# A change to a kernel

A Trainium2 kernel in raw Bass. Each change is traced through the code before it is run; then its result is given, and at the end why.

## The inputs

From the reference program:

~~~python
kernel_name = 'mk_cond_seq_d4_seqx_r4_2796f5'
~~~

The reference program's inputs, by name, type and shape:

~~~text
x: float32 [4, 512, 288]
cond_1152: float32 [4, 288]
L0_cond_w_adaln: float32 [288, 1728]
L0_cond_b_adaln: float32 [1728]
L0_cond_w_qkv: float32 [288, 864]
L0_cond_b_qkv: float32 [864]
L0_cond_w_proj: float32 [288, 288]
L0_cond_b_proj: float32 [288]
L0_cond_w_gate: float32 [288, 4]
L0_cond_w1: float32 [4, 288, 1152]
L0_cond_b1: float32 [4, 1152]
L0_cond_w2: float32 [4, 1152, 288]
L0_cond_b2: float32 [4, 288]
L1_cond_W_qkv: float32 [288, 864]
L1_cond_b_qkv: float32 [864]
L1_cond_W_proj: float32 [288, 288]
L1_cond_b_proj: float32 [288]
L1_cond_W_fc1: float32 [288, 1152]
L1_cond_b_fc1: float32 [1152]
L1_cond_W_fc2: float32 [1152, 288]
L1_cond_b_fc2: float32 [288]
L1_cond_W_ada: float32 [288, 1728]
L1_cond_b_ada: float32 [1728]
L2_cond_qkv_w: float32 [288, 864]
L2_cond_qkv_b: float32 [864]
L2_cond_proj_w: float32 [288, 288]
L2_cond_proj_b: float32 [288]
L2_cond_fc1_w: float32 [288, 1152]
L2_cond_fc1_b: float32 [1152]
L2_cond_fc2_w: float32 [1152, 288]
L2_cond_fc2_b: float32 [288]
L2_cond_ada_w: float32 [288, 1728]
L2_cond_ada_b: float32 [1728]
L3_cond_qkv_w: float32 [288, 864]
L3_cond_qkv_b: float32 [864]
L3_cond_out_w: float32 [288, 288]
L3_cond_out_b: float32 [288]
L3_cond_w1: float32 [288, 1152]
L3_cond_b1: float32 [1152]
L3_cond_w2: float32 [1152, 288]
L3_cond_b2: float32 [288]
L3_cond_ada_w: float32 [288, 1728]
L3_cond_ada_b: float32 [1728]
~~~

## The kernel

This version passes the check below. Parts that the changes do not touch are left out, as marked.

~~~python
import itertools
import numpy as np
import concourse.bass as bass
from concourse import mybir
from contextlib import ExitStack
F32 = mybir.dt.float32
F32R = mybir.dt.float32r
I32 = mybir.dt.int32
ALU = mybir.AluOpType
ACT = mybir.ActivationFunctionType
AX = mybir.AxisListType
B, T, C, H, D = 4, 512, 288, 16, 18
QT = T // 128
NI = 16
NE = 4
NCH = 9
V1 = D + 1
SCALE = float(D) ** -0.5
EPS = 1e-6
R2 = 98
BIG = float(2.0 ** 100)
NLT, NHT = 256 + C, 256 + C + 128
NSC = 3 * NHT
PE_NS = {"fc1": 1650, "fc2": 400, "proj": 930, "v": 930, "v2": 930, "qk": 1650, "turnx": 500, "turno": 500,
         "s1": 230, "s2": 450, "av": 230, "no": 500, "rows": 350, "qk2": 1650, "s1b": 1700, "s2b": 3000, "av2": 2500, "no2": 500, "rt": 3100}
MID_NS = (3500, 800, 600)
S1_0_NS = (0, 2500, 4000)
S1_NS = (5000, 400, 3000)
MID_AT = (6000, 11000)
QK_LAND = 12000
STK_LAND = 16000
ST_LAND = 14000
SP_JOBS = 3
BG = 3
HELD = 3
TURN_AT = 2
LEAD = 6
W_MID = 4
DEFER = 1
LAG = 2
RING_0 = (0, 1, 2, 3, 4, 5)
RING_A = (0, 1, 7)
RING_B = (0, 1, 4, 5)
RING_B2 = (4, 0, 5, 1)
RING_A2 = (0, 1, 2, 3, 4, 5, 6, 7)
QK_TILES = [(0, 7, 0, 0, 7 * D), (0, 7, 1, C + 2 * D, 7 * D), (7, 14, 0, 7 * D, 7 * D),
            (7, 14, 1, C + 9 * D, 7 * D), (14, 16, None, 14 * D, 4 * D)]
QK_COLS = [(0, 0, C), (C + 14 * D, C, 2 * D), (C, C + 2 * D, 14 * D)]
PIECES = [(0, e, s) for i in range(4) for e in range(NE) for s in range(3)]
PIECES += [(L, 0, s) for L in range(1, 4) for s in range(3)]
def r(ap):
    return ap.bitcast(F32R)
def view(ap, part, free, dims):
    step = ap.ap[0][0]
    return bass.AP(ap.tensor, ap.offset + part * step + free,
                   [[s * step if isp else s, n] for s, n, isp in dims])
class Waits:
    def __init__(self, e):
        self.e, self.most = e, {}
    def wait_ge(self, sem, count):
        if count > self.most.get(id(sem), 0):
            self.most[id(sem)] = count
            self.e.wait_ge(sem, count)
def plan(full, s_av, s_tn, s_fc2, s_qw):
    steps = []
    pe = [0]
    def put(*a):
        steps.append(a)
        pe[0] += PE_NS.get(a[0], 0)
# ... lines 70 to 72 left out
    def later(what, step, *a):
        rest[what] = (step, a)
    def next_hf():
        f = hf_n[0] % 2
        hf_n[0] += 1
        settle(("HF", f))
        return f
    def settle(what):
        if what in rest:
            step, a = rest.pop(what)
            step(*a)
    def bank(k):
        settle(k)
        fills[k] += 1
        if in_pair[k]:
            other[k, fills[k] - 1] = (k - 1, in_pair[k])
        return (k, fills[k] - 1)
    def pair(k):
        settle(k)
        settle(k + 1)
        fills[k] += 1
        if fills[k + 1]:
            other[k, fills[k] - 1] = (k + 1, fills[k + 1])
        in_pair[k + 1] = fills[k]
        return (k, fills[k] - 1)
    ring_of, ring_n = [RING_0], [0]
    def ring():
        ring_n[0] += 1
        return bank(ring_of[0][ring_n[0] % len(ring_of[0])])
    def rest_of_ring():
        now = ring_of[0]
        return tuple(now[(ring_n[0] + 1 + k) % len(now)] for k in range(len(now)))
# ... lines 105 to 126 left out
    def own(k):
        return jobs[k][0] == "f" or k < SP_JOBS
    def ahead():
        k = len(landed)
        if k >= len(jobs) or k >= n_st[0] + 2:
            return
        which = (own(k), k % 2)
        st_fill[which] += 16 * n_loads[jobs[k][0]]
        landed[k] = st_fill[which]
        put("st", jobs[k], k, left.get(k - 2))
        st_at[k] = pe[0]
    def stage(key):
        k = n_st[0]
        assert jobs[k] == key, (jobs[k], key)
        if k not in landed:
            ahead()
        n_st[0] += 1
        return k
    def arrive(key):
        k = n_st[0]
        if k not in landed:
            ahead()
        while not forced[0] and pe[0] < st_at[k] + ST_LAND:
            yield
    w_ready, w_free = {}, {}
    def split(key, dst):
        yield from arrive(key)
        k = stage(key)
        m = n_split[0]
        n_split[0] += 1
        put("split", key, k, landed[k], m, w_free.get(dst))
        yield
        put("fix", key, k, m)
        left[k] = ("split", m + 1)
        w_ready[key] = m + 1
        yield
        ahead()
        yield
    n_f, f_at, b2_free = [0], [0], {}
    def prep_f():
        n_ = n_f[0]
        k, x = n_ // 3, n_ % 3
        if k >= len(PIECES):
            return
        n_f[0] += 1
        if n_ % NCH == 0:
            put("b2in", k, n_ // NCH)
        if x == 0:
            yield from arrive(("f", k))
            f_at[0] = stage(("f", k))
        at, m = f_at[0], n_split[0]
        n_split[0] += 1
        put("split", ("f", n_), at, landed[at], m, w_free.get(("F", n_ % NCH)))
        yield
        yield
        yield
        put("fix", ("f", n_), at, m)
        w_ready["f", n_] = m + 1
        yield
        if x == 2:
            left[at] = ("split", m + 1)
            ahead()
            yield
        if n_ % NCH == 0:
            put("b2", n_ // NCH, b2_free.get(n_ // NCH % 2))
            yield
    gr_ready, mf_ready = {}, {}
    def ada(L):
        for j in range(3):
            yield from arrive(("ada", L, j))
            k = stage(("ada", L, j))
            for u in range(2):
                bk = ring()
                put("ada", L, j, u, k, landed[k], bk)
                if 2 * j + u in (2, 5):
                    gr_ready[L, (2 * j + u) // 3] = bk
                else:
                    mf_ready[L, (2 * j + u) // 3] = bk
                yield
            left[k] = ("full", bk)
            ahead()
            yield
    n_norm, n_turn, n_turn2, n_res = [0], [0], [0], [0, 0]
    hf_n, hf_free, hh_n, hh_free = [0], [None] * 2, [0], [None] * 3
    a_ready, a_free = [None, None], [None, None]
    norm_of, last_res = {}, [(0, 0)] * B
    n_xn, slot_free, in_ot = [0], [0, 0], {}
    def stats(i, slot):
        for q in range(QT):
            put("bn", i, q, last_res[i % 4], slot)
            yield
        for it in range(3):
            put("rs", it, slot, slot_free[slot])
            yield
        put("nb", slot)
        n_norm[0] += 1
    def normed(i, slot, m, turned=None):
        put("xn", i, slot, m, vw[0], turned)
        in_ot[n_xn[0]] = turned is not None
        norm_of[i] = n_xn[0]
        n_xn[0] += 1
        slot_free[slot] = 4 * n_xn[0]
    def norm(i):
        slot = 1
        yield from stats(i, slot)
        normed(i, slot, n_norm[0])
        yield
    def stats_ahead(i):
        yield from stats(i, 0)
        stats_of[i] = n_norm[0]
        yield
# ... lines 238 to 258 left out
    def turn_o(slot):
        for c in range(3):
            bk = ring()
            put("turno", c, slot, o_ready[0], bk, n_o[0], a_free[slot])
            n_o[0] += 1
            later(bk[0], put, "turno_lo", c, slot, bk, n_o[0])
            a_ready[slot] = ("free", bk)
            o_turned[0] = bk
            yield
            settle(bk[0])
# ... lines 269 to 272 left out
    def qk_in(i, p0, p1, grp, outs):
        qk_n[grp] += 12 * 16
        qk_at[i, grp] = pe[0]
        put("qkin", i, p0, p1, grp, outs, s2_done[3 if i == 12 else p1 // 2 - 1])
    at_end = (0,)
    def proj_qk2(i):
        for t in range(5):
            bk = ring()
            f = next_hf()
            put("qk2", i, t, bk, f, hf_free[f], a_ready[i % 2], w_ready["q", 2], qkd_free[i % 2])
            qw[f] += 16 if t < 4 else 32
            hf_free[f] = (s_qw[f], qw[f])
            yield
    stk_at = {}
    def stack(i):
        put("stk2", i, tuple(qw), s2_done[3])
        for u in range(2):
            qk_n[u] += 4 * 16 + (6 * 16 if i == 8 else 0)
        qkd_free[i % 2] = tuple(qk_n)
        stk_at[i] = pe[0]
# ... lines 293 to 328 left out
    def proj_v(i):
        for q in range(QT):
            bk = bank(2 + q)
            put("v", i, q, bk, a_ready[i % 2], w_ready["v", i // 4], v_done[0])
            v_ready[q] = bk
        a_free[i % 2] = bk
        w_free["q"] = w_free["v"] = bk
    m_n, m2_wait, mrow = [0] * 4, [None], {}
    hurry, stream, at_now = [False], [], [-1]
    def s1_step():
        while stream and next(stream[0], "end") == "end":
            stream.pop(0)
    def s1_stream():
        while stream:
            s1_step()
            yield
    def s1_steps(i):
        def rows(g, last):
            bk = ring()
            put("rows", i, g, bk, last, m2_wait[0])
            m_n[g] += 4 * 16
            m2_wait[0] = (g, m_n[g])
            mrow[g] = m_n[g]
            s1_at[0] = (i, g)
# ... lines 353 to 388 left out
        def s2(st):
            g, kt = st // 4, st % 4
            exps[st] = []
            for x in range(2):
                bk = pair(4 - 2 * x)
                put("s2", i, st, x, bk, mrow[g], pb_free[st % 3])
                exps[st].append(bk)
            for _ in range(2 if i == 0 else 1):
                s1_step()
            if kt == 3:
                s2_done[g] = bk
                s2_at[0] = (i, g)
# ... lines 401 to 413 left out
        def norm_o(g):
            bk = ring()
            put("no", i, g, acc[g], bk)
            os_free[0] = bk
            return bk
# ... lines 419 to 487 left out
            v_done[0] = bks[1]
            for half in range(2):
                put("os", i, u, bks[half], os_free[0])
                yield
                turned = ring()
                put("no2", i, half, u, bks[half], turned, pb_free[2] if half + u == 0 else None)
                os_free[0] = turned
                yield
        for sub in range(2):
            sw[sub] += 16
            put("scr", i, sub, turned)
        n_otr[0] += 1
        o_ready[0] = ("landed", n_otr[0])
        if i == 11:
            put("vt1", v_done[0])
        put("otr", i, tuple(sw), n_otr[0], n_o[0], n_turn[0])
        pb_free[2] = ("sw", tuple(sw))
        yield
    gb_ready, gb_free = [0, 0], [None, None]
    def gates(i, g):
        put("gates", i, g, gr_ready[i // 4, g], gb_free[g])
        gb_ready[g] += 16
    def residual(i, q, bk, g, e_=None):
        own = int(g == 0 and i >= 4)
        put("resmid" if own else "res", i, q, bk, g, gb_ready[g], n_res[own], e_)
        n_res[own] += 1
        last_res[i % 4] = (own, n_res[own])
        gb_free[g] = bk
    def project(i, q):
        bk = ring()
        a = (i + 1) % 2
        put("proj", i, q, bk, a_ready[a], w_ready["p", i // 4])
        a_free[a] = bk
        w_free["p"] = bk
        return bk
    n_cw, cw_free = [0], [None, None]
    def route(i):
        bk = ring()
        put("rt", i, bk, a_ready[(i + 1) % 2], w_ready["wg",])
        yield
        put("rt0", i)
# ... lines 529 to 538 left out
    def step_bg(n):
        while n > 0 and bg:
            if next(bg[0], "end") == "end":
                bg.pop(0)
            else:
                n -= 1
    def finish_bg(n):
        forced[0] = True
        step_bg(n)
        forced[0] = False
    def background():
        while True:
            step_bg(1)
            yield
    back = background()
    n_fc, n_f1, n_f2 = [0], [0], [0]
    def ffn_steps(i, experts=None):
        L = i // 4
# ... lines 557 to 559 left out
        base = n_fc[0]
        tiles = [(e_, half, j, n_first + NCH * e_ + j)
                 for e_ in experts or range(NE if L == 0 else 1) for half in range(2) for j in range(NCH)]
        nu = len(tiles) // 2
        acc, hid = [None] * 2, {}
# ... lines 565 to 578 left out
        def fc2(x, parts, more):
            u, hb = hid[x]
            for s_ in parts:
                e_, half, j, n_ = tiles[2 * x + s_]
                for t in range(2):
                    if j == 0:
                        acc[t] = bank(2 + t)
                    put("fc2", i, j, n_, t, acc[t], hb, u, s_)
                    if j == NCH - 1:
                        residual(i, 2 * half + t, acc[t], 1, e_ if L == 0 else None)
                        if L == 0:
                            cw_free[i % 2] = acc[t]
                if j == NCH - 1:
                    done = (full[3], acc[1][1] + 1)
                else:
                    n_f2[0] += 1
                    done = (s_fc2, n_f2[0])
                if half and last_use:
                    w_free["F", j] = done
                    if j == NCH - 1:
                        b2_free[(n_ // NCH) % 2] = done
                    bg.append(prep_f())
                if s_:
                    n_fc[0] = base + x + 1
                    hh_free[u] = done
                if more:
                    step_bg(BG)
                yield
        wait_lo = None
        for x in range(nu + LAG):
            first = x >= LAG and tiles[2 * (x - LAG)][1] != tiles[2 * (x - LAG) + 1][1]
            if first:
                yield from fc2(x - LAG, (0,), x < nu)
            new = fc1(x) if x < nu else None
            settle(wait_lo)
            wait_lo = new
            if x == nu - 1:
                last_fc1[0] = i
# ... lines 617 to 627 left out
    def drain(gen):
        for _ in gen:
            pass
    def weave(main, sides):
        last = [pe[0] + start for _, _, start in sides]
        for _ in main:
            for n, (side, gap, _) in enumerate(sides):
                if pe[0] >= last[n]:
                    next(side, None)
                    last[n] = pe[0] + gap
    last_fc1, turned_early, rows_turned = [-1], set(), set()
    def pre(i):
        if i not in turned_early:
            yield from turn_x(norm_of[i], i % 2, i // 4, 0, i % 4)
        yield from proj_qk2(i) if i // 4 == 2 else proj_qk(i)
    def mid(i):
        L, b = i // 4, i % 4
# ... lines 645 to 656 left out
        for _ in range(1 if L == 2 or early else W_MID):
# ... lines 658 to 685 left out
    for _ in range(3):
# ... lines 687 to 694 left out
    for _ in range(3):
# ... lines 696 to 701 left out
    for i in range(NI + 1):
        L, b = i // 4, i % 4
# ... lines 704 to 754 left out
        kind = 0 if i - 1 < 4 else 2 if (i + 1) // 4 == 2 else 1
        if i == 0:
            weave(itertools.takewhile(lambda _: not rows_turned, m), ((side, S1_0_NS[0], 0), (back, 0, 0)))
            gates(0, 1)
            ring_of[0] = RING_B
            weave(ffn_steps(0, (0,)), ((m, 0, 0), (side, S1_0_NS[1], 0)))
# ... lines 761 to 769 left out
def build(nc, x_in, cond, layers, gate_w, out):
    ctx = ExitStack()
    with ctx:
        def sb(name, shape):
            return ctx.enter_context(nc.sbuf_tensor(name, shape, F32))
        def sem(name):
            return ctx.enter_context(nc.semaphore(name))
        X = sb("X", [128, B * QT, C])
        A = [sb(f"A{n}", [128, 5, T]) for n in range(2)]
        WQ = sb("WQ", [128, 3, 2 * C])
        WQL = sb("WQL", [128, 2, 2 * C])
        WV = sb("WV", [128, 3, C])
        WVL = sb("WVL", [128, 2, C])
        WP = sb("WP", [128, 3, C])
        WPL = sb("WPL", [128, 2, C])
        FH = sb("FH", [128, NCH * NHT])
        FL = sb("FL", [128, NCH * NLT])
        ST = [sb(f"ST{n}", [128, NSC]) for n in range(2)]
        B2 = [sb(f"B2{n}", [128, C]) for n in range(2)]
        B2S = sb("B2S", [2, C])
        HF = [sb(f"HF{n}", [128, T]) for n in range(2)]
        HH = [sb(f"HH{n}", [128, 2, T]) for n in range(3)]
        QS = sb("QS", [128, 8, T])
        KS = sb("KS", [128, 8, T])
        VT = sb("VT", [128, QT, H * V1 + 13])
        PB = [sb(f"PB{n}", [128, 4, T]) for n in range(3)]
        OT = sb("OT", [128, QT, C])
        XN = sb("XN", [128, QT, C])
        TD = sb("TD", [128, C])
        TM = [sb(f"TM{n}", [128, C]) for n in range(2)]
        GB = sb("GB", [128, 2, C])
        GR = sb("GR", [36, 2, C])
        MF = [sb(f"MF{n}", [128, 4, 3, 4]) for n in range(2)]
        ID = sb("ID", [128, 128])
        ON = sb("ON", [128, 128])
        CT = sb("CT", [128, 3, 4])
        SL = sb("SL", [128, 3, 4])
        BN = sb("BN", [128, 2, QT, 6])
        MV = sb("MV", [128, 2, QT, 2])
        RS = sb("RS", [128, 2, QT])
        NB = sb("NB", [128, 2, QT])
        VV = sb("VV", [128, 2, 2, QT])
        OS = sb("OS", [128, T])
        MX = [sb(f"MX{n}", [128, 16]) for n in range(2)]
        M2 = sb("M2", [128, 2, 128])
        RD = [sb(f"RD{n}", [128, 16]) for n in range(2)]
        WG = sb("WG", [128, 3, 4])
        WGL = sb("WGL", [128, 2, 4])
        GL = sb("GL", [128, QT, 4])
        GK = sb("GK", [128, QT, 4])
        GC = sb("GC", [128, QT, 4])
        GE = sb("GE", [128, QT, 4])
        CW = [sb(f"CW{n}", [128, QT, 4]) for n in range(2)]
        GM = sb("GM", [128, QT])
        GS = sb("GS", [128, QT])
        PSA = ctx.enter_context(nc.psum_tensor("PSA", [128, 8 * 512], F32))
        PS = [PSA[:, n * 512:(n + 1) * 512] for n in range(8)]
        qkd = nc.dram_tensor("qkd", [2, 2, 2 * C, T], F32, kind="Internal").ap()
        vtd = nc.dram_tensor("vtd", [T, C], F32, kind="Internal").ap()
        msk = nc.dram_tensor("msk", [2, 4, 128], F32, kind="Internal").ap()
        scr = nc.dram_tensor("scr", [B, H * T * D], F32, kind="Internal").ap()
        full = [sem(f"bank{k}_full") for k in range(8)]
        free = [sem(f"bank{k}_read") for k in range(8)]
        s_init = sem("pool_constants_set")
        s_ramp = sem("pool_chain")
        s_x = [sem(f"x{b}_landed") for b in range(B)]
        s_c = sem("cond_landed")
# ... lines 837 to 841 left out
        s_wfix = sem("weights_tail_written")
        s_b2i = sem("b2_landed")
        s_b2 = sem("b2_split")
        s_stat = sem("norm_stats_written")
        s_xn = sem("norm_rows_written")
        s_tn = sem("turned_chunk_written")
        s_tn2 = sem("turned_chunk_high_written")
        s_ahi = sem("turned_output_high_written")
        s_qh = sem("qk_high_written")
        s_qw = [sem(f"qk_out{n}_landed") for n in range(3)]
        s_qk = [sem(f"qk_in{n}_landed") for n in range(3)]
        s_m = [sem(f"max_rows{g}_landed") for g in range(4)]
        s_m2 = sem("max_rows_split")
        s_av = sem("av_step_done")
        s_res = sem("residual_added")
        s_resmid = sem("middle_residual_added")
        s_gb = [sem(f"gate_rows{g}_landed") for g in range(2)]
        s_gelu = sem("hidden_written")
        s_fc2 = sem("fc2_tile_done")
        s_own = sem("dve_chain")
        s_msk = sem("mask_stored")
        s_vt1 = sem("vt_set_to_one")
        s_vw = sem("v_rows_landed")
        s_vr = sem("v_stack_landed")
        s_sw = [sem(f"scr{n}_landed") for n in range(2)]
        s_otr = sem("attention_rows_landed")
        s_gl = sem("gate_logits_ready")
        s_ge = sem("gate_exp_written")
        s_cw = sem("gate_weights_written")
        s_out = sem("out_landed")
        steps, other = plan(full, s_av, s_tn, s_fc2, s_qw)
        pbf = [PB[n][:, :, :].rearrange("p a n -> p (a n)") for n in range(3)]
        VF = VT[:, :, :].rearrange("p a n -> p (a n)")
        x_v = x_in.rearrange("b (q p) c -> b p q c", p=128)
        o_v = out.rearrange("b (q p) c -> b p q c", p=128)
        def flat(ap):
            return ap[:, :, :].rearrange("p a n -> p (a n)")
        def w_loads(w, bias, c0, ncol, o0, o1, o2):
            def two(s):
                return view(s[:, :], 0, o0, [(1, 128, True), (o1 - o0, 2, False), (1, ncol, False)])
            return [
                (two, w[0:256, c0:c0 + ncol].rearrange("(a p) n -> p a n", a=2)),
                (lambda s: s[0:96, o2:o2 + ncol],
                 w[256:288, c0:c0 + ncol].unsqueeze(0).to_broadcast([3, 32, ncol])),
                (lambda s: s[96:98, o2:o2 + ncol],
                 bias[:, c0:c0 + ncol].to_broadcast([2, ncol])),
            ]
        def loads_of(key):
            kind = key[0]
            if kind == "wg":
                return [
                    (lambda s: s[:, 0:8].rearrange("p (a n) -> p a n", a=2),
                     gate_w[0:256, :].rearrange("(a p) n -> p a n", a=2)),
                    (lambda s: s[0:96, 8:12], gate_w[256:288, :].unsqueeze(0).to_broadcast([3, 32, 4])),
                ]
            if kind == "f":
                L, e_, s_ = PIECES[key[1]]
                w = layers[L]
                w1, b1, c0 = w["w1"][e_], w["b1"][e_], s_ * 384
                def part(p0, p1, f0, n):
                    return lambda t: view(t[:, :], p0, f0, [(1, p1 - p0, True), (NHT, 3, False), (1, n, False)])
# ... lines 903 to 927 left out
        def split_of(key):
            if key[0] == "q":
                return flat(WQ), flat(WQL), 0, 6 * C, 4 * C, (4 * C, 2 * C)
            if key[0] == "v":
                return flat(WV), flat(WVL), 0, 3 * C, 2 * C, (2 * C, C)
            if key[0] == "p":
                return flat(WP), flat(WPL), 0, 3 * C, 2 * C, (2 * C, C)
            if key[0] == "wg":
                return flat(WG), flat(WGL), 0, 12, 8, (8, 4)
            j = key[1] % NCH
            return (FH[:, j * NHT:(j + 1) * NHT], FL[:, j * NLT:(j + 1) * NLT], key[1] % 3 * NHT, NHT, NLT,
                    (NLT, 128))
        def terms(a, wh, wl, wlast, rows=R2):
            return [(a[:, 0, :], wh[0]), (a[:, 1, :], wh[1]), (a[:, 2, :], wh[0]), (a[:, 3, :], wh[1]),
                    (a[:, 0, :], wl[0]), (a[:, 1, :], wl[1]), (a[0:rows, 4, :], wlast[0:rows])]
        def cols(t_, i, qt, rows, j):
            return view(t_[:, :, :], 32 * qt, i % 2 * H * 128 + j, [(1, rows, True), (32, 64, False)])
        def sp_program(e):
# ... lines 946 to 952 left out
            for kind, *a in steps:
# ... lines 954 to 971 left out
                elif kind == "qk_lo":
# ... lines 973 to 979 left out
                    for f0, row0, nrow in parts:
                        e.dma_start(qkd[i % 2, :, f0:f0 + nrow, :].rearrange("c f n -> f c n"),
                                    HH[u][row0:row0 + nrow, :, :]).then_inc(s_qw[u], 16)
                elif kind == "qk2":
                    i, t, (bk, n), f, _, _, _, old = a
# ... lines 985 to 1061 left out
                elif kind == "rows2":
                    i, u, _, _ = a
                    w.wait_ge(s_m2, 2 * (i - 8) + u + 1)
                    for qt in (2 * u, 2 * u + 1):
                        for half in range(2):
                            e.dma_start(view(QS[:, :, :], 32 * qt + D + 4, i % 2 * H * 128 + 16 * half,
                                             [(1, 1, True), (32, 64, False), (1, 16, False)]),
                                        M2[64 * half:64 * half + 64, 0, qt * 16:qt * 16 + 16]).then_inc(s_m[u], 16)
                elif kind == "scr":
                    i, sub, (bk, n) = a
                    w.wait_ge(free[bk], n + 1)
                    e.dma_start(scr[i % 4, :].rearrange("(k r z e) -> z k r e", k=64, r=4, z=2)[sub],
                                pbf[2][64 * sub:64 * sub + 64, 0:1152].rearrange("p (r e) -> p r e", r=4)
                                ).then_inc(s_sw[sub], 16)
                elif kind == "otr":
                    i, outs, n, turned, turned_x = a
                    w.wait_ge(s_sw[0], outs[0])
                    w.wait_ge(s_sw[1], outs[1])
                    w.wait_ge(s_ahi, turned)
                    w.wait_ge(s_tn, turned_x)
                    e.dma_start(OT[:, :, 0:C], scr[i % 4, :].rearrange("(q p c) -> p q c", p=128, c=C)
                                ).then_inc(s_otr, 16)
                elif kind == "gates":
                    i, g, gr, old = a
                    w.wait_ge(free[gr[0]], gr[1] + 1)
                    if old is not None:
                        w.wait_ge(free[old[0]], old[1] + 1)
                    e.dma_start(GB[:, g, :], view(GR[:, :, :], 32 * (i // 4 % 2) + i % 4, g * C,
                                                  [(1, 1, True), (0, 128, False), (1, C, False)])).then_inc(s_gb[g], 16)
                elif kind == "out":
                    b, need = a
                    w.wait_ge(s_res, need)
                    e.dma_start(o_v[b], X[:, b * QT:(b + 1) * QT, :]).then_inc(s_out, 16)
                    last_out += 16
            w.wait_ge(s_out, last_out)
        def pool_program(e):
            w = Waits(e)
            ramp = 0
            e.memset(CT[:, :, :], 0.0).then_inc(s_init, 1)
            e.memset(SL[:, :, :], 1.0).then_inc(s_init, 1)
            for n in range(2):
                e.memset(ST[n][:, :], 0.0).then_inc(s_init, 1)
            e.memset(ID[:, :], 0.0).then_inc(s_init, 1)
            w.wait_ge(s_init, 5)
            e.affine_select(out=ID[:, :], in_=ID[:, :], compare_op=ALU.not_equal, fill=1.0, base=0,
                            pattern=[[-1, 128]], channel_multiplier=1).then_inc(s_init, 1)
            e.memset(ON[:, :], 0.0).then_inc(s_init, 1)
            for n in range(2):
                e.memset(A[n][:, 4, :], 1.0).then_inc(s_init, 1)
            e.memset(KS[:, :, :], 1.0).then_inc(s_init, 1)
            e.memset(VT[:, :, :], 1.0).then_inc(s_init, 1)
            for n, (v0, v1) in enumerate(((0.0, 1.0), (-BIG, 0.0))):
                e.memset(TM[n][0:4, 0:128], v0).then_inc(s_init, 1)
                w.wait_ge(s_init, 12 + 2 * n)
                e.affine_select(
                    out=TM[n][0:4, 0:128].rearrange("p (s j) -> p s j", s=4),
# ... lines 1118 to 1121 left out
            for n in range(2):
                e.memset(B2[n][:, :], 0.0).then_inc(s_init, 1)
            for kind, *a in steps:
                if kind == "st" and a[0][0] != "f" and a[1] >= SP_JOBS:
                    key, k, left = a
                    if left is None:
                        w.wait_ge(s_init, 4)
                    elif left[0] == "full":
                        w.wait_ge(full[left[1][0]], left[1][1] + 1)
                    else:
                        w.wait_ge(s_wlo, left[1])
                        w.wait_ge(s_wfix, left[1])
                    for dst, src in loads_of(key):
                        e.dma_start(dst(ST[k % 2]), src).then_inc(s_st[k % 2], 16)
                elif kind == "b2in":
                    k, kk = a
                    w.wait_ge(s_b2, kk)
                    L, e_, _ = PIECES[k]
                    e.dma_start(B2S[:, :], layers[L]["b2"][e_].to_broadcast([2, C])).then_inc(s_b2i, 16)
                elif kind == "b2":
                    kk, old = a
                    u = kk % 2
                    w.wait_ge(s_b2i, 16 * (kk + 1))
                    w.wait_ge(s_init, 18)
                    if old is not None:
                        w.wait_ge(*old)
                    e.tensor_copy(r(B2[u][0:2, :]), B2S[:, :]).then_inc(s_ramp, 1)
                    ramp += 1
                    w.wait_ge(s_ramp, ramp)
                    e.tensor_tensor(r(B2[u][0:2, :]), B2S[:, :], B2[u][0:2, :], ALU.subtract).then_inc(s_ramp, 1)
                    ramp += 1
                    w.wait_ge(s_ramp, ramp)
                    e.tensor_copy(r(B2[u][0:1, :]), B2S[0:1, :]).then_inc(s_b2, 1)
                elif kind == "res":
                    i, q, (bk, n), _, _, m, _ = a
                    b = i % 4
                    w.wait_ge(free[bk], n + 1)
                    e.tensor_tensor(X[:, b * QT + q, :], X[:, b * QT + q, :], TM[m % 2][:, :],
                                    ALU.add).then_inc(s_res, 1)
                elif kind == "vt1":
                    done, = a
                    w.wait_ge(full[done[0]], done[1] + 1)
                    e.memset(VT[:, :, :], 1.0).then_inc(s_vt1, 1)
        def act_program(e):
            w = Waits(e)
            w.wait_ge(s_init, 2)
            w.wait_ge(s_c, 48)
            e.activation(SL[:, 0:2, :], CT[:, 0:2, :], ACT.Silu).then_inc(s_sl, 1)
            e.activation(SL[0:32, 2, :], CT[0:32, 2, :], ACT.Silu).then_inc(s_sl, 1)
            for kind, *a in steps:
                if kind == "xn":
                    i, slot, m, stored, turned = a
                    b = i % 4
                    rows = XN
                    if turned is None:
# ... lines 1177 to 1181 left out
                    for q in range(QT):
                        e.activation(rows[:, q, :], X[:, b * QT + q, :], ACT.Identity,
                                     bias=NB[:, slot, q:q + 1], scale=RS[:, slot, q:q + 1]).then_inc(s_xn, 1)
                elif kind == "turnx":
                    c, slot, m, (bk, n), L, b, f, mf, _, old, _ = a
# ... lines 1187 to 1191 left out
                    e.activation(HF[f][0:np_, :], PS[bk][0:np_, :], ACT.Identity,
                                 scale=MF[L % 2][0:np_, 1, c, b:b + 1],
                                 bias=MF[L % 2][0:np_, 0, c, b:b + 1]).then_inc(free[bk], 1)
                elif kind == "turnx2":
                    c, slot, m, (bk, n), L, b, mf, old, _ = a
# ... lines 1197 to 1207 left out
                    e.activation(PS[bk][0:np_, :], PS[bk][0:np_, :], ACT.Identity,
                                 scale=MF[L % 2][0:np_, 3, c, b:b + 1],
                                 bias=MF[L % 2][0:np_, 2, c, b:b + 1]).then_inc(s_tn2, 1)
                elif kind == "turno":
                    c, slot, _, (bk, n), x, old = a
# ... lines 1213 to 1219 left out
                elif kind == "qk":
                    i, t, (bk, n), u, x, old, _, _, _ = a
                    M = QK_TILES[t][4]
                    if old is not None:
                        w.wait_ge(*old)
                    w.wait_ge(full[bk], n + 1)
                    e.copy(r(HH[u][0:M, 0, :]), PS[bk][0:M, :]).then_inc(s_qh, 1)
                elif kind == "qk2":
                    i, t, (bk, n), f, old, _, _, _ = a
                    M = QK_TILES[t][4]
# ... lines 1230 to 1291 left out
        def dve_program(e):
# ... lines 1293 to 1295 left out
            for kind, *a in steps:
                if kind == "fix":
# ... lines 1298 to 1300 left out
                    e.tensor_tensor(r(hi[64:R2 - 1, f0:f0 + nf]), ST[k % 2][64:R2 - 1, s0 + f0:s0 + f0 + nf],
                                    hi[64:R2 - 1, f0:f0 + nf], ALU.subtract).then_inc(s_wfix, 1)
                    e.tensor_tensor(r(lo), ST[k % 2][:, s0:s0 + nl], hi[:, 0:nl], ALU.subtract).then_inc(s_wlo, 1)
                elif kind == "ada":
                    L, j, u, k, _, (bk, n) = a
# ... lines 1306 to 1310 left out
                    else:
# ... lines 1312 to 1315 left out
                        e.tensor_scalar(MF[L % 2][0:32, vi, 2:3, :], PS[bk][0:32, 8:12].rearrange("p (c b) -> p c b", b=4),
                                        add, None, ALU.add).then_inc(free[bk], 1)
                elif kind == "bn":
                    i, q, need, slot = a
# ... lines 1320 to 1327 left out
                elif kind == "rs":
                    it, slot, old = a
                    if it == 0:
                        w.wait_ge(s_own, own)
                        w.wait_ge(s_xn, old)
                        e.tensor_scalar(VV[:, slot, 0, :], MV[:, slot, :, 1], EPS, None, ALU.add).then_inc(s_own, 1)
                        own += 1
                        w.wait_ge(s_own, own)
# ... lines 1336 to 1339 left out
                        e.tensor_scalar(RS[:, slot, :].bitcast(I32), VV[:, slot, 1, :].bitcast(I32),
                                        -1.0, float(0x5f3759df), ALU.mult, ALU.add).then_inc(s_own, 1)
                        own += 1
                    w.wait_ge(s_own, own)
                    e.tensor_tensor(VV[:, slot, 1, :], RS[:, slot, :], RS[:, slot, :], ALU.mult).then_inc(s_own, 1)
                    own += 1
                    w.wait_ge(s_own, own)
# ... lines 1347 to 1349 left out
                    w.wait_ge(s_own, own)
                    e.scalar_tensor_tensor(RS[:, slot, :], VV[:, slot, 1, :], 1.5, RS[:, slot, :], ALU.add, ALU.mult).then_inc(s_own, 1)
                    own += 1
                elif kind == "nb":
                    slot, = a
                    w.wait_ge(s_own, own)
                    e.scalar_tensor_tensor(NB[:, slot, :], MV[:, slot, :, 0], -1.0, RS[:, slot, :], ALU.mult, ALU.mult).then_inc(s_stat, 1)
                elif kind == "turnx_lo":
                    c, slot, (bk, n), f, old = a
# ... lines 1359 to 1368 left out
                    if c < 2:
                        e.tensor_tensor(r(A[slot][:, 2 + c, :]), HF[f][:, :], A[slot][:, c, :],
                                        ALU.subtract).then_inc(s_tn, 1)
                    else:
                        e.tensor_tensor(r(A[slot][32:64, 4, :]), HF[f][0:32, :], A[slot][0:32, 4, :],
                                        ALU.subtract).then_inc(s_tn, 1)
                elif kind == "turnx2_lo":
                    c, slot, (bk, n), written = a
                    w.wait_ge(s_tn2, written)
                    if c < 2:
                        e.tensor_tensor(r(A[slot][:, 2 + c, :]), PS[bk][:, :], A[slot][:, c, :],
                                        ALU.subtract).then_inc(free[bk], 1)
                    else:
                        e.tensor_tensor(r(A[slot][32:64, 4, :]), PS[bk][0:32, :], A[slot][0:32, 4, :],
                                        ALU.subtract).then_inc(free[bk], 1)
                elif kind == "turno_lo":
                    c, slot, (bk, n), x = a
                    w.wait_ge(s_ahi, x)
                    if c < 2:
                        e.tensor_tensor(r(A[slot][:, 2 + c, :]), PS[bk][:, :], A[slot][:, c, :],
                                        ALU.subtract).then_inc(free[bk], 1)
                    else:
                        e.tensor_tensor(r(A[slot][32:64, 4, :]), PS[bk][0:32, :], A[slot][0:32, 4, :],
                                        ALU.subtract).then_inc(free[bk], 1)
                elif kind == "qk_lo":
                    i, t, (bk, n), u, x, _ = a
                    M = QK_TILES[t][4]
                    w.wait_ge(s_qh, x)
                    e.tensor_tensor(r(HH[u][0:M, 1, :]), PS[bk][0:M, :], HH[u][0:M, 0, :],
                                    ALU.subtract).then_inc(free[bk], 1)
                elif kind == "s1_max":
                    p, q, x, (bk, n) = a
# ... lines 1401 to 1403 left out
                elif kind == "rows":
# ... lines 1405 to 1407 left out
                    w.wait_ge(full[bk], n + 1)
                    e.tensor_scalar(r(M2[0:16, 0, :]), PS[bk][0:16, 0:128], -1.0, None, ALU.mult).then_inc(s_own, 1)
                    own += 1
                    w.wait_ge(s_own, own)
                    e.scalar_tensor_tensor(r(M2[0:16, 1, :]), PS[bk][0:16, 0:128], -1.0, M2[0:16, 0, :],
                                           ALU.mult, ALU.subtract).then_inc(free[bk], 1)
                elif kind == "no":
                    i, g, _, (bk, n) = a
# ... lines 1416 to 1421 left out
                    e.tensor_tensor(
                        OT[:, :, 72 * g:72 * g + 72].rearrange("p q (h d) -> p q h d", d=D), v[:, :, :, 0:D],
                        view(RD[x][:, :], 0, 0, [(1, 128, True), (4, 4, False), (1, 4, False), (0, D, False)]),
                        ALU.mult).then_inc(free[bk], 1)
                elif kind == "s1b_max":
                    i, qt, st, (bk, n), old = a
# ... lines 1428 to 1432 left out
                elif kind == "rows2":
# ... lines 1434 to 1436 left out
                    for bk, n in maxima:
                        w.wait_ge(free[bk], n + 1)
                    e.tensor_scalar(M2[:, 0, cs], OS[:, cs], -1.0, None, ALU.mult).then_inc(s_m2, 1)
                elif kind == "no2":
                    i, half, u, _, (bk, n), old = a
# ... lines 1442 to 1457 left out
                elif kind == "res":
# ... lines 1459 to 1461 left out
                    if i == 0:
                        w.wait_ge(s_msk, 32)
                    w.wait_ge(s_gb[g], gb)
                    if e_ is not None:
                        w.wait_ge(s_cw, i + 1)
                    w.wait_ge(full[bk], n + 1)
                    e.scalar_tensor_tensor(TM[m % 2][:, :], PS[bk][:, 0:C],
                                           1.0 if e_ is None else CW[i % 2][:, q, e_:e_ + 1],
                                           GB[:, g, :], ALU.mult, ALU.mult).then_inc(free[bk], 1)
                elif kind == "resmid":
                    i, q, (bk, n), g, gb, m, _ = a
                    x = X[:, i % 4 * QT + q, :]
                    if m:
                        w.wait_ge(s_resmid, m)
                    w.wait_ge(s_gb[g], gb)
                    w.wait_ge(full[bk], n + 1)
                    e.tensor_tensor(TD[:, :], PS[bk][:, 0:C], GB[:, g, :], ALU.mult).then_inc(free[bk], 1)
                    w.wait_ge(free[bk], n + 1)
                    e.tensor_tensor(x, x, TD[:, :], ALU.add).then_inc(s_resmid, 1)
                elif kind == "rt":
                    i, (bk, n), _, _ = a
# ... lines 1483 to 1489 left out
                elif kind == "rtk":
                    i, j = a
                    for lo, hi, op in ((j + 1, 4, ALU.is_ge), (0, j, ALU.is_gt)):
# ... lines 1493 to 1498 left out
                        w.wait_ge(s_own, own)
                        e.tensor_tensor(GK[:, :, lo:hi], GK[:, :, lo:hi], GC[:, :, lo:hi], ALU.add).then_inc(s_own, 1)
                        own += 1
                elif kind == "rte":
# ... lines 1503 to 1509 left out
                    e.tensor_tensor(GL[:, :, :], GL[:, :, :],
                                    view(GM[:, :], 0, 0, [(1, 128, True), (1, QT, False), (0, 4, False)]),
                                    ALU.subtract).then_inc(s_gl, 1)
                elif kind == "rtw":
                    i, m, old = a
                    w.wait_ge(s_ge, m + 1)
                    e.tensor_tensor(GE[:, :, :], GE[:, :, :], GK[:, :, :], ALU.mult).then_inc(s_own, 1)
                    own += 1
                    w.wait_ge(s_own, own)
# ... lines 1519 to 1526 left out
                    e.tensor_tensor(CW[i % 2][:, :, :], GE[:, :, :],
                                    view(GM[:, :], 0, 0, [(1, 128, True), (1, QT, False), (0, 4, False)]),
                                    ALU.mult).then_inc(s_cw, 1)
                elif kind == "hid":
                    (bk, n), written, u = a
                    w.wait_ge(s_gelu, written)
                    e.tensor_tensor(r(HH[u][:, 1, :]), PS[bk][:, :], HH[u][:, 0, :],
                                    ALU.subtract).then_inc(free[bk], 1)
        def pe_program(e):
            w = Waits(e)
            def may_fill(bk, n):
                if n:
                    w.wait_ge(free[bk], n)
                if (bk, n) in other:
                    w.wait_ge(free[other[bk, n][0]], other[bk, n][1])
            def a_wait(ready):
                if ready[0] == "tn":
                    w.wait_ge(s_tn, ready[1])
                else:
                    w.wait_ge(free[ready[1][0]], ready[1][1] + 1)
            def token_rows(a, wh, wl, wlast, q, bk):
                tt = terms(a, wh, wl, wlast)
                for n, (x_, w_) in enumerate(tt):
                    m = e.matmul(PS[bk][:, 0:C], r(x_[:, q * 128:(q + 1) * 128]), r(w_),
                                 start=(n == 0), stop=(n == 6))
                return m
            for kind, *a in steps:
# ... lines 1554 to 1574 left out
                elif kind in ("turnx", "turnx2"):
# ... lines 1576 to 1579 left out
                    for q in range(QT):
                        w.wait_ge(s_xn, 4 * m + q + 1)
                        if c < 2:
                            t = e.transpose(PS[bk][:, q * 128:(q + 1) * 128], rows[:, q, c * 128:(c + 1) * 128], ID[:, :])
# ... lines 1584 to 1725 left out
                elif kind == "proj":
# ... lines 1727 to 1729 left out
                    w.wait_ge(s_wfix, wm)
                    may_fill(bk, n)
                    token_rows(A[(i + 1) % 2], [WP[:, 0, :], WP[:, 1, :]], [WPL[:, 0, :], WPL[:, 1, :]],
                               WP[:, 2, :], q, bk).then_inc(full[bk], 1)
                elif kind == "rt":
# ... lines 1735 to 1738 left out
                    w.wait_ge(s_wfix, wm)
                    may_fill(bk, n)
                    for q in range(QT):
                        for z, (x_, w_) in enumerate(tt):
                            m = e.matmul(PS[bk][:, 4 * q:4 * q + 4], r(x_[:, q * 128:(q + 1) * 128]), r(w_),
                                         start=(z == 0), stop=(z == 6))
                    m.then_inc(full[bk], 1)
                elif kind == "fc1":
                    i, two, (bk, n), ready, wm, _, _ = a
                    a_wait(ready)
                    w.wait_ge(s_whi, max(wm))
                    may_fill(bk, n)
                    for s_, (_, half, j, _) in enumerate(two):
                        wh = [FH[:, j * NHT + c * 128:j * NHT + c * 128 + 128] for c in range(2)]
                        wl = [FL[:, j * NLT + c * 128:j * NLT + c * 128 + 128] for c in range(2)]
                        wlast = FH[:, j * NHT + NLT:(j + 1) * NHT]
                        for z, (x_, w_) in enumerate(terms(A[(i + 1) % 2], wh, wl, wlast)):
                            if z == 4:
                                w.wait_ge(s_wlo, wm[s_])
                                w.wait_ge(s_wfix, wm[s_])
                            m = e.matmul(PS[bk][:, s_ * 256:(s_ + 1) * 256], r(w_),
                                         r(x_[:, half * 256:(half + 1) * 256]), start=(z == 0), stop=(z == 6))
                    m.then_inc(full[bk], 1)
                elif kind == "fc2":
                    i, j, n_, t, (bk, n), (hb, hn), u, s_ = a
                    wh = FH[:, j * NHT + 256:j * NHT + NLT]
                    wl = FL[:, j * NLT + 256:(j + 1) * NLT]
                    tk = slice(s_ * 256 + t * 128, s_ * 256 + t * 128 + 128)
                    w.wait_ge(free[hb], hn + 1)
                    if j == 0:
                        w.wait_ge(s_init, 18)
                        w.wait_ge(s_b2, n_ // NCH + 1)
                        may_fill(bk, n)
                        e.matmul(PS[bk][:, 0:C], r(ON[:, :]), r(B2[(n_ // NCH) % 2][:, :]), start=True, stop=False)
                    for z, (c, w_) in enumerate(((0, wh), (1, wh), (0, wl))):
                        m = e.matmul(PS[bk][:, 0:C], r(HH[u][:, c, tk]), r(w_), start=False,
                                     stop=(j == NCH - 1 and z == 2))
                    if j == NCH - 1:
                        m.then_inc(full[bk], 1)
                    elif t == 1:
                        m.then_inc(s_fc2, 1)
        block = ctx.enter_context(nc.Block())
        block.sync(sp_program)
        block.gpsimd(pool_program)
        block.scalar(act_program)
        block.vector(dve_program)
        block.tensor(pe_program)
_NAMES = [
    ("L0_cond_", ["w_adaln", "b_adaln", "w_qkv", "b_qkv", "w_proj", "b_proj", "w1", "b1", "w2", "b2"]),
    ("L1_cond_", ["W_ada", "b_ada", "W_qkv", "b_qkv", "W_proj", "b_proj", "W_fc1", "b_fc1", "W_fc2", "b_fc2"]),
    ("L2_cond_", ["ada_w", "ada_b", "qkv_w", "qkv_b", "proj_w", "proj_b", "fc1_w", "fc1_b", "fc2_w", "fc2_b"]),
    ("L3_cond_", ["ada_w", "ada_b", "qkv_w", "qkv_b", "out_w", "out_b", "w1", "b1", "w2", "b2"]),
]
def kernel(**inputs):
    import concourse.bacc as bacc
    from concourse.bass_utils import run_bass_kernel_spmd as run
    nc = bacc.Bacc("TRN2", target_bir_lowering=False, num_devices=1, dynamic_dma_scratch_size=1024)
    arrays = {}
    def arg(name):
        a = np.ascontiguousarray(inputs[name])
        arrays["in_" + name] = a
        return nc.dram_tensor("in_" + name, a.shape, mybir.dt.from_np(a.dtype), kind="ExternalInput").ap()
    def row(ap):
        return ap.rearrange("(a n) -> a n", a=1)
    x, cond = arg("x"), arg("cond_1152")
    layers = []
    for n, (pre, names) in enumerate(_NAMES):
        a = [arg(pre + s) for s in names]
        if n == 0:
            w1 = [a[6][e] for e in range(NE)]
            b1 = [a[7][e:e + 1, :] for e in range(NE)]
            w2 = [a[8][e] for e in range(NE)]
            b2 = [a[9][e:e + 1, :] for e in range(NE)]
        else:
            w1, b1, w2, b2 = [a[6]], [row(a[7])], [a[8]], [row(a[9])]
# ... lines 1814 to 1816 left out
    out = nc.dram_tensor("out_0", (B, T, C), F32, kind="ExternalOutput").ap()
# ... lines 1818 to 1821 left out
~~~

## The check

Each version is built for the chip and then run in the instruction-level simulator with its race detector on. The run must end, and the outputs must be finite and agree with the reference within bounds. A version can fail by a data race, a semaphore race, a deadlock, NaN or inf, wrong values, a read of memory that it has not written, or a refusal by the build. The simulator fills memory that was never written with NaN and refuses most reads of bytes that still belong to an earlier tile.

## Change 1, to the kernel above

~~~diff
--- before.py
+++ after.py
@@ -169,7 +169,7 @@
         if k >= len(PIECES):
             return
         n_f[0] += 1
-        if n_ % NCH == 0:
+        if n_ % NCH == 0 and PIECES[k][0] == 0:
             put("b2in", k, n_ // NCH)
         if x == 0:
             yield from arrive(("f", k))
@@ -187,8 +187,11 @@
             left[at] = ("split", m + 1)
             ahead()
             yield
-        if n_ % NCH == 0:
+        if n_ % NCH == 0 and PIECES[k][0] == 0:
             put("b2", n_ // NCH, b2_free.get(n_ // NCH % 2))
+            yield
+        elif n_ % NCH == 0:
+            put("b2row", k, n_ // NCH, b2_free.get(n_ // NCH % 2))
             yield
     gr_ready, mf_ready = {}, {}
     def ada(L):
@@ -503,10 +506,13 @@
         put("otr", i, tuple(sw), n_otr[0], n_o[0], n_turn[0])
         pb_free[2] = ("sw", tuple(sw))
         yield
-    gb_ready, gb_free = [0, 0], [None, None]
+    gb_ready, gb_free, n_bias = [0, 0], [None, None], [0]
     def gates(i, g):
-        put("gates", i, g, gr_ready[i // 4, g], gb_free[g])
+        put("gates", i, g, gr_ready[i // 4, g], gb_free[g], n_bias[0] if g else 0)
         gb_ready[g] += 16
+        if g and i >= 4:
+            put("bias", i, 4 * NE + i // 4 - 1, gb_ready[1], 4 * (norm_of[i] + 1))
+            n_bias[0] += 1
     def residual(i, q, bk, g, e_=None):
         own = int(g == 0 and i >= 4)
         put("resmid" if own else "res", i, q, bk, g, gb_ready[g], n_res[own], e_)
@@ -595,7 +601,7 @@
                     done = (s_fc2, n_f2[0])
                 if half and last_use:
                     w_free["F", j] = done
-                    if j == NCH - 1:
+                    if j == NCH - 1 and L == 0:
                         b2_free[(n_ // NCH) % 2] = done
                     bg.append(prep_f())
                 if s_:
@@ -796,6 +802,7 @@
         OT = sb("OT", [128, QT, C])
         XN = sb("XN", [128, QT, C])
         TD = sb("TD", [128, C])
+        TB = sb("TB", [128, C])
         TM = [sb(f"TM{n}", [128, C]) for n in range(2)]
         GB = sb("GB", [128, 2, C])
         GR = sb("GR", [36, 2, C])
@@ -857,6 +864,7 @@
         s_resmid = sem("middle_residual_added")
         s_gb = [sem(f"gate_rows{g}_landed") for g in range(2)]
         s_gelu = sem("hidden_written")
+        s_bias = sem("bias_gated")
         s_fc2 = sem("fc2_tile_done")
         s_own = sem("dve_chain")
         s_msk = sem("mask_stored")
@@ -1082,8 +1090,9 @@
                     e.dma_start(OT[:, :, 0:C], scr[i % 4, :].rearrange("(q p c) -> p q c", p=128, c=C)
                                 ).then_inc(s_otr, 16)
                 elif kind == "gates":
-                    i, g, gr, old = a
+                    i, g, gr, old, biased = a
                     w.wait_ge(free[gr[0]], gr[1] + 1)
+                    w.wait_ge(s_bias, biased)
                     if old is not None:
                         w.wait_ge(free[old[0]], old[1] + 1)
                     e.dma_start(GB[:, g, :], view(GR[:, :, :], 32 * (i // 4 % 2) + i % 4, g * C,
@@ -1096,7 +1105,7 @@
             w.wait_ge(s_out, last_out)
         def pool_program(e):
             w = Waits(e)
-            ramp = 0
+            ramp, biases = 0, 0
             e.memset(CT[:, :, :], 0.0).then_inc(s_init, 1)
             e.memset(SL[:, :, :], 1.0).then_inc(s_init, 1)
             for n in range(2):
@@ -1152,9 +1161,31 @@
                     ramp += 1
                     w.wait_ge(s_ramp, ramp)
                     e.tensor_copy(r(B2[u][0:1, :]), B2S[0:1, :]).then_inc(s_b2, 1)
+                elif kind == "b2row":
+                    k, kk, old = a
+                    w.wait_ge(s_b2, 4 * NE)
+                    w.wait_ge(s_ramp, ramp)
+                    if old is not None:
+                        w.wait_ge(*old)
+                    L, e_, _ = PIECES[k]
+                    e.dma_start(B2[kk % 2][:, :], layers[L]["b2"][e_].to_broadcast([128, C])).then_inc(s_b2i, 16)
+                elif kind == "bias":
+                    i, kk, gb, normed = a
+                    b = i % 4
+                    w.wait_ge(s_b2i, 16 * (kk + 1))
+                    w.wait_ge(s_gb[1], gb)
+                    w.wait_ge(s_xn, normed)
+                    w.wait_ge(s_ramp, ramp)
+                    e.tensor_tensor(TB[:, :], GB[:, 1, :], B2[kk % 2][:, :], ALU.mult).then_inc(s_bias, 1)
+                    biases += 1
+                    w.wait_ge(s_bias, biases)
+                    for q in range(QT):
+                        e.tensor_tensor(X[:, b * QT + q, :], X[:, b * QT + q, :], TB[:, :], ALU.add).then_inc(s_ramp, 1)
+                        ramp += 1
                 elif kind == "res":
                     i, q, (bk, n), _, _, m, _ = a
                     b = i % 4
+                    w.wait_ge(s_ramp, ramp)
                     w.wait_ge(free[bk], n + 1)
                     e.tensor_tensor(X[:, b * QT + q, :], X[:, b * QT + q, :], TM[m % 2][:, :],
                                     ALU.add).then_inc(s_res, 1)
@@ -1766,12 +1797,13 @@
                     tk = slice(s_ * 256 + t * 128, s_ * 256 + t * 128 + 128)
                     w.wait_ge(free[hb], hn + 1)
                     if j == 0:
+                        may_fill(bk, n)
+                    if j == 0 and i < 4:
                         w.wait_ge(s_init, 18)
                         w.wait_ge(s_b2, n_ // NCH + 1)
-                        may_fill(bk, n)
                         e.matmul(PS[bk][:, 0:C], r(ON[:, :]), r(B2[(n_ // NCH) % 2][:, :]), start=True, stop=False)
                     for z, (c, w_) in enumerate(((0, wh), (1, wh), (0, wl))):
-                        m = e.matmul(PS[bk][:, 0:C], r(HH[u][:, c, tk]), r(w_), start=False,
+                        m = e.matmul(PS[bk][:, 0:C], r(HH[u][:, c, tk]), r(w_), start=(i >= 4 and j == 0 and z == 0),
                                      stop=(j == NCH - 1 and z == 2))
                     if j == NCH - 1:
                         m.then_inc(full[bk], 1)
~~~

### Trace

1. The hunks in order.
- `prep_f`: `b2in` and `b2` are kept for layer 0 pieces only. Later layers emit `b2row`, which touches `B2`, `s_b2i`, `s_b2` and `s_ramp`.
- `gates`: takes a fifth field, the bias count. With g=1 and i>=4 it is followed by `bias`.
- `ffn_steps`: `b2_free` is recorded only for L == 0.
- Allocations: `TB` [128, 288] and the semaphore `s_bias`.
- `sp_program`: `gates` waits on `s_bias`.
- `pool_program`: new `b2row` and `bias` branches, and a `s_ramp` wait in `res`.
- `pe_program`: `may_fill` moves up, the bias matmul runs only for i < 4, and `start` is computed.

2. Set numbers. `PIECES` has 4·4·3 = 48 layer 0 entries and then 9 more. With three tiles per piece, n_ runs 0..170. Sets n_//9 are 0..15 for layer 0, and 16, 17, 18 for layers 1, 2, 3. `4 * NE + i // 4 - 1` gives 16 for i=4..7, 17 for i=8..11 and 18 for i=12..15. The slots are B2[0], B2[1], B2[0], and `b2row` writes the same kk % 2. The indices agree.

3. Counts on `s_b2i`. Sixteen `b2in` loads give 256. The three `b2row` loads bring it to 272, 288 and 304. `bias` waits for 16·17=272, 288 and 304. Could set 17's load fill the count that bias 4 waits for, as the Trainium skill warns for two DMAs in flight on one semaphore? The set 17 load is queued by `prep_f` after the last use of layer 1 weights, at i=7. Pool has by then passed bias 4's wait, because both stand in the one Pool stream. The first `b2row` follows `w.wait_ge(s_b2, 4 * NE)`, and each `b2` waits for its own load, so all 256 have landed. No mixing of counts.

4. Overwriting B2. Set 16 goes to B2[0], whose last PE reader is set 14. `b2_free[0]` is that set's `done`, `(full[3], acc[1][1] + 1)`, recorded at expert 2, half 1, j=8. `prep_f` for n_=144 is appended at expert 3, half 1, j=0, which is later. Set 17 goes to B2[1] and waits on set 15's `done`. Set 18 returns to B2[0], whose readers are now the Pool multiplications of i=4..7. Each was followed by `w.wait_ge(s_bias, biases)` before the next Pool work. Rows 2..127 now hold bias values instead of zeros, but no matmul reads B2 after layer 0, as the branch has `i < 4`. The overwrite closes on those waits.

5. Does `bias` ever stand ahead of its `b2row` in the Pool stream? That would hang, since Pool would wait for a DMA that it has not issued. Tile 144 is queued during i=3's last expert, eight tiles before its end, and `step_bg(BG)` takes three steps per tile while `more` holds. `gates(4, 1)` is called in lines that are left out, and nothing printed puts it first.

6. Adding early to X. The second norm must read X before the bias is added. `bias` waits `4 * (norm_of[i] + 1)` on `s_xn`. `normed` sets `norm_of[i] = n_xn[0]` before incrementing, and each `xn` increments `s_xn` four times, so the count covers all four rows. Is it the second norm's number? For i=0 `gates(0, 1)` comes after the rows are turned, hence after `normed`. For i>=4 the call is in a left-out part. Given the second norm's number, its `bn` reads and the earlier `resmid` additions precede that `xn` through `s_stat` and `last_res`.

7. After the bias. The four additions raise `s_ramp`. Each `res` now has `w.wait_ge(s_ramp, ramp)` before it reads X, so the read-add chain on Pool is ordered by completion. The next layer's `bn` waits on `last_res`, a `s_res` count reached only by those later `res` instructions. The output DMA also waits on `s_res`. For q=3, bias and residual are in order as for q=0.

8. TB. The multiply writes it after `w.wait_ge(s_ramp, ramp)`, so the earlier additions have read it. The additions follow `s_bias`. All of TB is written before it is read. GpSimd touches only SBUF here, so the operands are legal as to memory space.

9. GB[:, 1]. `bias` waits on `s_gb[1]` for the count just raised by `gates`. The next `gates(i+1, 1)` carries `n_bias[0]`: 0 at i=4, 1 at i=5, 11 at i=15. The GB overwrite therefore follows the multiply's read. `bias` i does not need `gates` i+1, so no cycle is formed. `gates` with g=0 carries 0 and writes the other half.

10. PSUM. For i>=4 and j=0, z=0 has `start` true on `PS[bk]`, once per bank and group. The other matmuls accumulate. Both t banks get their own start. For i<4 the bias matmul starts and all the others have `start` false. `may_fill` still precedes the first write. The value is psum·gate plus b2·gate instead of (psum+b2)·gate, which is equal apart from rounding. Layer 0, with its expert weights, is unchanged.

11. Space in bytes per partition. X 18432, A 20480, attention and projection weights 23040, FH and FL 43776, ST 16128, B2 and B2S 3456: subtotal 125312. HF 4096, HH 12288, QS and KS 32768, VT 5072, PB 24576: 204112. OT, XN, TD, TM, GB and GR add 17280: 221392. The small tensors add 5712: 227104. TB brings 1152: 228256. The partition has 229376, less the scratch of 1024: 228352. That leaves 96 bytes.

12. If each tensor is rounded up to 32 bytes, VT, CT, SL, WG, GM and GS gain 16 each, 96 in all, and the sum is exactly 228352. It still fits. Builder constants, if they exist and are padded, would exceed it. The printed code shows none, so this stays a risk and not a finding.

13. Engine legality of the load. `b2row` reads a [1, 288] row broadcast to 128 partitions. A source may repeat, and every destination element is named once. There is no cast, as `B2` and the bias are float32.

14. Weighing. No printed line breaks. The riskiest new access is Pool's early addition into X, closed by `w.wait_ge(s_xn, normed)` on one side and `w.wait_ge(s_ramp, ramp)` in `res` on the other. What remains is the full SBUF and the unseen place of the `gates(i, 1)` calls. The forecast is a pass.

Verdict before the run: it passes the check (chance of passing: 71 in 100).

### Result

The version was refused by the build.

~~~text
AssertionError: ran out of SBUF while allocating tensor CW0 (dt.float32[128, 4, 4]); need 64B, have 32B (base=229312, top=229344)
  line 1850, in kernel: build(nc, x, cond, layers, gate_w, out)
  line 829, in build: CW = [sb(f"CW{n}", [128, QT, 4]) for n in range(2)]
  line 780, in sb: return ctx.enter_context(nc.sbuf_tensor(name, shape, F32))
~~~

## Trying a fix

The message refuses `CW0`: it needs 64 bytes and has 229344 - 229312 = 32. `CW0`, `CW1`, `GM` and `GS` still need 64 + 64 + 32 + 32 = 192 bytes once padded to 32, so the program is 160 bytes short. The change's own `TB = sb("TB", [128, C])` takes 288 * 4 = 1152 bytes; without it 992 would stay free. Steps 11 and 12 missed that the allocator's base and top leave less room than their total. A repair must give the gated bias a place without new bytes. `B2S` has only two rows but already reserves 1152 bytes on every partition. Only `b2in` and `b2` use it, all in layer 0, and `bias` runs later, so one 128-row tensor can serve both. `TD` would not do, because `resmid` uses it on the Vector engine.

~~~diff
--- before.py
+++ after.py
@@ -793,5 +793,6 @@
         ST = [sb(f"ST{n}", [128, NSC]) for n in range(2)]
         B2 = [sb(f"B2{n}", [128, C]) for n in range(2)]
-        B2S = sb("B2S", [2, C])
+        TB = sb("TB", [128, C])
+        B2S = TB[0:2, :]
         HF = [sb(f"HF{n}", [128, T]) for n in range(2)]
         HH = [sb(f"HH{n}", [128, 2, T]) for n in range(3)]
@@ -803,5 +804,4 @@
         XN = sb("XN", [128, QT, C])
         TD = sb("TD", [128, C])
-        TB = sb("TB", [128, C])
         TM = [sb(f"TM{n}", [128, C]) for n in range(2)]
         GB = sb("GB", [128, 2, C])
~~~

The base at `CW0` falls by 1152 to 228160, and the last 192 bytes end at 228352, below 229344. The new sharing is ordered: `b2row` waits for `s_b2` at 16, the last read of `B2S`, and precedes the first `bias` on Pool. Slicing `B2S` again works as it does for `PS`. The remaining risks are older ones: where the left-out lines call `gates(i, 1)`, and how the build treats unrounded loads into `B2`. Chance of passing: 75 in 100.

The patched version was refused by the build.

~~~text
DOES NOT COMPILE: [INTERNAL_ERROR] [NCC_INLA001] Unhandled exception with message: === BIR verification failed ===
Reason: Instruction output is consumed by FP32r matmult I-12588 but is not rounded to FP32r
Instruction: I-2221
Opcode: DMACopy
Instruction Source: (DMACopy: I-2221)Source Kernel "kernel:"File "kernel.py",line 1171
Output index: 0
Argument AP:
Access Pattern: [[288,128],[1,288]]
Offset: 0
Memory Location: {B20}@SB<0,123008>(128x1152)#Internal DebugInfo: <B20||[128, 288]>
[cut]
~~~

### A second try, on top of the first

The run shows that the first try cured the space fault, which had hidden this one. The build now refuses the `DMACopy` of line 1171, whose output is `B20`, 128 rows of 288: the load that `b2row` makes into `B2[kk % 2][:, :]`. The fc2 matmul of layer 0 reads `r(B2[...])`, and a plain float32 load does not round to FP32r. That the matmul runs only for i < 4 does not exempt the load. `B21` has the same slip through set 17. A cast would round the bias, so the load needs a tensor that no matmul reads. `TB` is one, but the product then needs another 1152 bytes and 992 are free. A product of 144 columns takes 576, so `bias` works in two halves, and `n_bias` must rise by 2 for each.

~~~diff
--- before.py
+++ after.py
@@ -513,5 +513,5 @@
         if g and i >= 4:
             put("bias", i, 4 * NE + i // 4 - 1, gb_ready[1], 4 * (norm_of[i] + 1))
-            n_bias[0] += 1
+            n_bias[0] += 2
     def residual(i, q, bk, g, e_=None):
         own = int(g == 0 and i >= 4)
@@ -795,4 +795,5 @@
         TB = sb("TB", [128, C])
         B2S = TB[0:2, :]
+        TP = sb("TP", [128, C // 2])
         HF = [sb(f"HF{n}", [128, T]) for n in range(2)]
         HH = [sb(f"HH{n}", [128, 2, T]) for n in range(3)]
@@ -1169,5 +1170,5 @@
                         w.wait_ge(*old)
                     L, e_, _ = PIECES[k]
-                    e.dma_start(B2[kk % 2][:, :], layers[L]["b2"][e_].to_broadcast([128, C])).then_inc(s_b2i, 16)
+                    e.dma_start(TB[:, :], layers[L]["b2"][e_].to_broadcast([128, C])).then_inc(s_b2i, 16)
                 elif kind == "bias":
                     i, kk, gb, normed = a
@@ -1176,11 +1177,13 @@
                     w.wait_ge(s_gb[1], gb)
                     w.wait_ge(s_xn, normed)
-                    w.wait_ge(s_ramp, ramp)
-                    e.tensor_tensor(TB[:, :], GB[:, 1, :], B2[kk % 2][:, :], ALU.mult).then_inc(s_bias, 1)
-                    biases += 1
-                    w.wait_ge(s_bias, biases)
-                    for q in range(QT):
-                        e.tensor_tensor(X[:, b * QT + q, :], X[:, b * QT + q, :], TB[:, :], ALU.add).then_inc(s_ramp, 1)
-                        ramp += 1
+                    for c0 in (0, C // 2):
+                        cs = slice(c0, c0 + C // 2)
+                        w.wait_ge(s_ramp, ramp)
+                        e.tensor_tensor(TP[:, :], GB[:, 1, cs], TB[:, cs], ALU.mult).then_inc(s_bias, 1)
+                        biases += 1
+                        w.wait_ge(s_bias, biases)
+                        for q in range(QT):
+                            e.tensor_tensor(X[:, b * QT + q, cs], X[:, b * QT + q, cs], TP[:, :], ALU.add).then_inc(s_ramp, 1)
+                            ramp += 1
                 elif kind == "res":
                     i, q, (bk, n), _, _, m, _ = a
~~~

`B2` again has only its old writers, and no matmul reads `TB` or `TP`. The end of the allocations rises to 228352 + 576 = 228928, below 229344. One bias buffer suffices if, as is likely, set 17's `b2row` follows bias 7 on Pool, where `s_bias` and `s_ramp` have been waited for. `gates` now waits for both halves. The unseen places of `gates(i, 1)` against the second norm remain the main risk, since no version with the change has yet run. Chance of passing: 77 in 100.

The patched version passed the check.

The pass confirms that the space now suffices and that `b2row` no longer loads a tensor which the FP32r matmul reads; it was not run on a chip. The patch cures both faults for the check and keeps the early bias, at the price of two products and eight additions per batch. `b2row` keeps its `old` wait, which guarded `B2` and is no longer needed. The first forecast's order of `b2row` before `bias` rests on left-out lines. So does the order that lets one `TB` serve sets 16, 17 and 18, each `b2row` after the last `bias` of the layer before. The first try's demand for a place "without new bytes" was too strict: up to 992 bytes were free, and `TP` takes 576 of them.

## Why change 1 failed

Two rules decide the case. The first is capacity: the Trainium skill's page on SBUF gives 224 KiB per partition, and the message shows how much of it the allocator can still hand out. The passing kernel had the same list without `TB` and kept 992 B spare.

The second is the build's rule, shown by the second message: a `DMACopy` from a kernel input whose output an FP32r matmul consumes is refused if that output is not rounded to FP32r. Not every plain write is refused, since the passing kernel's `e.memset(B2[n][:, :], 0.0)` was let through. The verifier applied it to a load issued for later layers, although the matmul reads `B2` only in layer 0. Before the change the DMA went to `B2S`, which no matmul reads, and Pool wrote the bias rows of `B2` through `r(...)`, split into a high row and a remainder.

On a chip. The build refuses this version, so no program exists and nothing reaches a chip.

The trace in hindsight. Step 12 went wrong. Its tensor sum and padding recount correctly: 228256 + 96 = 228352, exactly 229376 − 1024. It then said "It still fits", which assumed, unchecked, that nothing beyond the scratch is reserved; it named builder constants only as a risk. Below `CW0` the message's base implies 128 B more than the padded tensors and that scratch, likely the builder's own, and its top is 32 B short of 224 KiB. Those 160 B are the overrun. The printed code gave the warning, since `TB` took the whole nominal rest. Step 11's "That leaves 96 bytes" counts neither the padding nor those 160 B.

The second fault was missed at two steps. Step 4 held that "no matmul reads B2 after layer 0", which settles the values but not the verifier's test of the load. Step 13 found the load legal because there is no cast, and did not ask whether its destination feeds an FP32r matmul; the absence of rounding is what the build refused.

Step 14's "No printed line breaks" is false: the `TB` line and the load into `B2` both do. The patched version passed with its waits on `s_b2i`, `s_xn`, `s_ramp` and `s_gb[1]`, so the check showed no further fault there.

To carry over. When a change adds an SBUF tensor to a nearly full raw kernel, add up the padded bytes per partition. Treat a sum that meets 224 KiB less the declared scratch with nothing to spare as a likely refusal, since here, by the recount, another 160 B were not available. When a change sends a plain load into an existing tensor, also look for any FP32r matmul that reads that tensor, even in an earlier phase.
